# Attention head phase re-paced by one step, with merged Vector-engine evacuations for q, v, the softmax denominators and the activation-quant scale

A Trainium2 kernel in raw Bass for eight cores, reviewed for correctness before it was run.

## The reference

~~~python
import numpy as np
import jax
import jax.numpy as jnp
def _softmax(x, axis=-1):
    return jax.nn.softmax(x, axis=axis)
def _gelu(x):
    return jax.nn.gelu(x, approximate=True)
def _silu(x):
    return jax.nn.silu(x)
def _sigmoid(x):
    return jax.nn.sigmoid(x)
def _layernorm(x, axis=-1, eps=1e-5):
    m = jnp.mean(x, axis=axis, keepdims=True)
    v = jnp.var(x, axis=axis, keepdims=True)
    return (x - m) / jnp.sqrt(v + eps)
def _scatter_add(tgt, idx, src, axis=0):
    return tgt.at[idx].add(src)
def _segment_sum(src, seg, n):
    return jax.ops.segment_sum(src, seg, n)
kernel_name = 'mk_prb_d1_jaxref_1024_a08d0b'
def setup_inputs(seed: int = 0):
    np.random.seed(seed)
    _w = jnp.asarray
    def _L0_attn_setup():
        import jax, jax.numpy as jnp
        import numpy as np
        NUM_HEADS = 16
        PAD_ID = 0.0
        key = jax.random.key(seed)
        ks = jax.random.split(key, 9)
        B, T, C = (2, 2048, 1024)
        x = jax.random.normal(ks[0], (B, T, C), dtype=jnp.float32)
        lim = (6.0 / (C + C)) ** 0.5
        def w(k):
            return jax.random.uniform(k, (C, C), dtype=jnp.float32, minval=-lim, maxval=lim)
        def b(k):
            return jax.random.uniform(k, (C,), dtype=jnp.float32)
        return {'x': x, 'wq_w': w(ks[1]), 'wq_b': b(ks[2]), 'wk_w': w(ks[3]), 'wk_b': b(ks[4]), 'wv_w': w(ks[5]), 'wv_b': b(ks[6]), 'wo_w': w(ks[7]), 'wo_b': b(ks[8])}
    _L0_attn_in = _L0_attn_setup()
    def _L0_ffn_setup():
        import jax, jax.numpy as jnp
        import numpy as np
        B, S, D_MODEL, D_HIDDEN = (4, 2048, 1024, 4096)
        def act_quant(x):
            scale = 127.0 / jnp.clip(jnp.max(jnp.abs(x), axis=-1, keepdims=True), 1e-05)
            return jnp.clip(jnp.round(x * scale), -128, 127) / scale
        def weight_quant(w):
            scale = 1.0 / jnp.clip(jnp.mean(jnp.abs(w)), 1e-05)
            return jnp.clip(jnp.round(w * scale), -1, 1) / scale
        def bit_linear(x, w):
            xq = x + jax.lax.stop_gradient(act_quant(x) - x)
            wq = w + jax.lax.stop_gradient(weight_quant(w) - w)
            return jnp.einsum('bsd,hd->bsh', xq, wq)
        def depthwise_conv1d(x_bcl, w, b):
            y = jax.lax.conv_general_dilated(x_bcl, w, window_strides=(1,), padding=[(1, 1)], dimension_numbers=('NCH', 'OIH', 'NCH'), feature_group_count=x_bcl.shape[1])
            return y + b[None, :, None]
        key = jax.random.key(seed)
        ks = jax.random.split(key, 5)
        lim1 = 1.0 / np.sqrt(D_MODEL)
        lim2 = 1.0 / np.sqrt(D_HIDDEN)
        limc = 1.0 / np.sqrt(3.0)
        return {'x': jax.random.normal(ks[0], (B, S, D_MODEL), dtype=jnp.float32), 'w1': jax.random.uniform(ks[1], (D_HIDDEN, D_MODEL), jnp.float32, -lim1, lim1), 'conv_w': jax.random.uniform(ks[2], (D_HIDDEN, 1, 3), jnp.float32, -limc, limc), 'conv_b': jax.random.uniform(ks[3], (D_HIDDEN,), jnp.float32, -limc, limc), 'w2': jax.random.uniform(ks[4], (D_MODEL, D_HIDDEN), jnp.float32, -lim2, lim2)}
    _L0_ffn_in = _L0_ffn_setup()
    _d = {
        "L0_attn_x": _L0_attn_in["x"],
        "L0_attn_wq_w": _L0_attn_in["wq_w"],
        "L0_attn_wq_b": _L0_attn_in["wq_b"],
        "L0_attn_wk_w": _L0_attn_in["wk_w"],
        "L0_attn_wk_b": _L0_attn_in["wk_b"],
        "L0_attn_wv_w": _L0_attn_in["wv_w"],
        "L0_attn_wv_b": _L0_attn_in["wv_b"],
        "L0_attn_wo_w": _L0_attn_in["wo_w"],
        "L0_attn_wo_b": _L0_attn_in["wo_b"],
        "L0_ffn_w1": _L0_ffn_in["w1"],
        "L0_ffn_conv_w": _L0_ffn_in["conv_w"],
        "L0_ffn_conv_b": _L0_ffn_in["conv_b"],
        "L0_ffn_w2": _L0_ffn_in["w2"],
    }
    _x0 = _d["L0_attn_x"]
    _d["L0_attn_x"] = jax.random.normal(jax.random.fold_in(jax.random.key(seed), 1), (8, 2048, 1024), dtype=_x0.dtype)
    del _x0
    return _d
def reference(L0_attn_x, L0_attn_wq_w, L0_attn_wq_b, L0_attn_wk_w, L0_attn_wk_b, L0_attn_wv_w, L0_attn_wv_b, L0_attn_wo_w, L0_attn_wo_b, L0_ffn_w1, L0_ffn_conv_w, L0_ffn_conv_b, L0_ffn_w2):
    def _L0_attn_ref(x, wq_w, wq_b, wk_w, wk_b, wv_w, wv_b, wo_w, wo_b):
        import jax, jax.numpy as jnp
        import numpy as np
        NUM_HEADS = 16
        PAD_ID = 0.0
        B, T, C = x.shape
        H = NUM_HEADS
        Dh = C // H
        scale = Dh ** (-0.5)
        q = (x @ wq_w.T + wq_b).reshape(B, T, H, Dh)
        k = (x @ wk_w.T + wk_b).reshape(B, T, H, Dh)
        v = (x @ wv_w.T + wv_b).reshape(B, T, H, Dh)
        scores = jnp.einsum('bthd,bshd->bhts', q, k) * scale
        key_mask = (x[:, :, 0] != PAD_ID)[:, None, None, :]
        scores = jnp.where(key_mask, scores, -jnp.inf)
        attn = jax.nn.softmax(scores, axis=-1)
        out = jnp.einsum('bhts,bshd->bthd', attn, v).reshape(B, T, C)
        return out @ wo_w.T + wo_b
    def _L0_ffn_ref(x, w1, conv_w, conv_b, w2):
        import jax, jax.numpy as jnp
        import numpy as np
        B, S, D_MODEL, D_HIDDEN = (4, 2048, 1024, 4096)
        def act_quant(x):
            scale = 127.0 / jnp.clip(jnp.max(jnp.abs(x), axis=-1, keepdims=True), 1e-05)
            return jnp.clip(jnp.round(x * scale), -128, 127) / scale
        def weight_quant(w):
            scale = 1.0 / jnp.clip(jnp.mean(jnp.abs(w)), 1e-05)
            return jnp.clip(jnp.round(w * scale), -1, 1) / scale
        def bit_linear(x, w):
            xq = x + jax.lax.stop_gradient(act_quant(x) - x)
            wq = w + jax.lax.stop_gradient(weight_quant(w) - w)
            return jnp.einsum('bsd,hd->bsh', xq, wq)
        def depthwise_conv1d(x_bcl, w, b):
            y = jax.lax.conv_general_dilated(x_bcl, w, window_strides=(1,), padding=[(1, 1)], dimension_numbers=('NCH', 'OIH', 'NCH'), feature_group_count=x_bcl.shape[1])
            return y + b[None, :, None]
        h = bit_linear(x, w1)
        h = depthwise_conv1d(h.transpose(0, 2, 1), conv_w, conv_b)
        h = h.transpose(0, 2, 1)
        h = jax.nn.silu(h)
        return bit_linear(h, w2)
    x = L0_attn_x
    xn = _layernorm(x, axis=-1)
    x = x + _L0_attn_ref(xn, L0_attn_wq_w, L0_attn_wq_b, L0_attn_wk_w, L0_attn_wk_b, L0_attn_wv_w, L0_attn_wv_b, L0_attn_wo_w, L0_attn_wo_b) + _L0_ffn_ref(xn, L0_ffn_w1, L0_ffn_conv_w, L0_ffn_conv_b, L0_ffn_w2)
    return x
~~~

## The kernel before

This version passed the check below.

Parts that the change does not touch are left out, as marked.

~~~python
import numpy as np
import ml_dtypes
from contextlib import ExitStack
import concourse.bass as bass
import concourse.mybir as mybir
from concourse.bass_utils import run_bass_kernel_spmd
from concourse.alu_op_type import AluOpType as OP
F32 = mybir.dt.float32
BF16 = mybir.dt.bfloat16
FP8 = mybir.dt.float8e4
I32 = mybir.dt.int32
RSEED = float(0x5F3759DF)
AF = mybir.ActivationFunctionType
AX = mybir.AxisListType.X
T, C, H, DH, DF = 2048, 1024, 16, 64, 4096
NT = T // 128
NCH = C // 128
NJC = DF // 128
NHP = H // 2
QB = 512
NQB = T // QB
TBS = 512
NTB = T // TBS
M32 = 12582912.0
M64 = 6755399441055744.0
EPS = 1e-5
# ... lines 27 to 29 left out
NP = 5
NB1 = 4
def _build():
    nc = bass.Bass("TRN2", target_bir_lowering=False)
    def din(name, shape, dt=F32):
        return nc.dram_tensor(name, list(shape), dt, kind="ExternalInput").ap()
# ... lines 36 to 45 left out
    out_d = nc.dram_tensor("out", [T, C], F32, kind="ExternalOutput").ap()
    w1q_d = nc.dram_tensor("w1q_stage", [NJC // 2, 128, 2048], FP8, kind="Internal").ap()
    w2q_d = nc.dram_tensor("w2q_stage", [NJC // 2, 128, 2048], FP8, kind="Internal").ap()
    res_d = nc.dram_tensor("res_stage", [T, C], F32, kind="Internal").ap()
    st = ExitStack()
    E = st.enter_context
    semn, cnt = {}, {}
    def sem(name):
        if name not in semn:
            semn[name] = E(nc.semaphore(name))
# ... lines 56 to 62 left out
    identf = E(nc.sbuf_tensor("identf_s", [128, 128], F32))
    identb = E(nc.sbuf_tensor("identb_s", [128, 128], BF16))
    ones128 = E(nc.sbuf_tensor("ones128_s", [128, 128], F32))
    bqc = E(nc.sbuf_tensor("bqc", [128, 8], F32))
    bkc = E(nc.sbuf_tensor("bkc", [128, 8], F32))
    bvc = E(nc.sbuf_tensor("bvc", [128, 8], F32))
    cws = E(nc.sbuf_tensor("cws", [128, 96], F32))
    cwe = E(nc.sbuf_tensor("cwe_s", [128, 192], F32))
    cbc = E(nc.sbuf_tensor("cbc", [128, 32], F32))
    meff = E(nc.sbuf_tensor("meff", [128, 1], F32))
    meffneg = E(nc.sbuf_tensor("meffneg", [128, 1], F32))
    keep = E(nc.sbuf_tensor("keep", [128, 16], F32))
    negm = E(nc.sbuf_tensor("negm", [128, 16], F32))
    rstd = E(nc.sbuf_tensor("rstd", [128, 16], F32))
    nmr = E(nc.sbuf_tensor("nmr", [128, 16], F32))
    mvar = E(nc.sbuf_tensor("mvar", [128, 2 * 16], F32))
    mvv = mvar.ap().rearrange("p (t k) -> p t k", k=2)
    ln_w = E(nc.sbuf_tensor("ln_w", [128, 4 * 4], F32))
    shc = E(nc.sbuf_tensor("shc", [128, 16], F32))
    bst = E(nc.sbuf_tensor("bst", [128, 2 * 12], F32))
    wsum = E(nc.sbuf_tensor("wsum", [128, 2 * 32], F32))
    sw = E(nc.sbuf_tensor("sw", [128, 2], F32))
    mw = E(nc.sbuf_tensor("mw", [128, 2], F32))
    tiny = E(nc.sbuf_tensor("tiny", [128, 16], F32))
    mx4 = E(nc.sbuf_tensor("mx4", [128, 4], F32))
    rc4 = E(nc.sbuf_tensor("rc4", [128, 4], F32))
    rden = E(nc.sbuf_tensor("rden", [128, 8], F32))
    xqT = E(nc.sbuf_tensor("xqT", [128, NCH * 2048], BF16))
    xqTv = xqT.ap().rearrange("p (c t) -> p c t", c=NCH)
    att = ExitStack()
    A = att.enter_context
    xnT = A(nc.sbuf_tensor("xnT", [128, NCH * 2048], BF16))
    xnTv = xnT.ap().rearrange("p (c t) -> p c t", c=NCH)
    wv_sb = A(nc.sbuf_tensor("wv_sb", [128, 2 * 4096], BF16))
    wqk = A(nc.sbuf_tensor("wqk", [128, 4 * 1024], BF16))
    g_xh = nc.sbuf_tensor("xhead", [128, 8 * 1024], F32); xh = g_xh.__enter__()
    g_xh.__exit__(None, None, None)
    ctx = A(nc.sbuf_tensor("ctx", [128, NCH * 2048], BF16))
    ctxv = ctx.ap().rearrange("p (c t) -> p c t", c=NCH)
    strm = A(nc.sbuf_tensor("strm", [128, 4 * 1024], F32))
    g_z8 = nc.sbuf_tensor("z8", [128, 4 * 1024], FP8); z8 = g_z8.__enter__()
    g_z8.__exit__(None, None, None)
    qbuf = A(nc.sbuf_tensor("qbuf", [128, 2 * 1024], BF16))
    kT = A(nc.sbuf_tensor("kroll", [128, 2 * 2048], BF16))
    kTv = kT.ap().rearrange("p (s t) -> p s t", s=2)
    qz = A(nc.sbuf_tensor("qz", [128, 4 * 1024], BF16))
    v_sb = A(nc.sbuf_tensor("v_sb", [128, NT * H * 65], BF16))
    v_v = v_sb.ap().rearrange("p (t h d) -> p t h d", t=NT, h=H)
    probs = A(nc.sbuf_tensor("probs", [128, NP * 1024], BF16))
    cn = A(nc.sbuf_tensor("cn", [128, 2 * 512], BF16))
    cnv = cn.ap().rearrange("p (s q d) -> p s q d", s=2, q=4)
    psV = A(nc.psum_tensor("psV", [128, 1024], F32))
    psQ = A(nc.psum_tensor("psQ", [128, 1024], F32))
    psS = A(nc.psum_tensor("psS", [128, 2048], F32))
    blk = E(nc.Block())
    def on(engname, fn):
        getattr(blk, engname)(fn)
    def w_src(ch):
        if ch < W1CH:
            r, h = ch // 4, ch % 4
            return w1_d[r * 128:(r + 1) * 128, h * 1024:(h + 1) * 1024]
        return w2_d[(ch - W1CH) * 128:(ch - W1CH + 1) * 128, :]
    NW = W1CH + W2CH
    NIT = NHP * NQB
    NSTEP = NIT * NT
    HS = NT - 5
    jobs = []
    head_after = {i: [] for i in range(NT + 1)}
    for i in range(1, NT + 1):
        if i % 4 == 0:
            head_after[i].append(("k", 0, i // 4 - 1))
        if i == 4:
            head_after[i].append(("q", 0, 0))
        if i == 14:
            head_after[i].append(("q", 1, 0))
        head_after[i].append(("v", i - 1, 0))
        jobs += head_after[i]
    strm_items = []
    for n in range(NT):
        strm_items += [("w", ch) for ch in range(4 * n, 4 * n + 4)] + [("x", n)]
    strm_items.insert(strm_items.index(("x", NT - 1)), ("m", 0))
    strm_items += [("gap", 0)] + [("z", ch) for ch in range(NW)]
    part_us = {"w": [1.2], "x": [0.9, 1.2, 0.9, 1.8], "m": [0.3], "gap": [5.0],
               "z": [0.8, 0.8, 0.9]}
    evac_us = {"k": 0.75, "q": 1.55, "v": 0.6, "t": 0.75, "x": 0.65, "m": 1.0}
    norm_us = 1.5
    n_pieces = {"k": 8, "q": 8, "v": 8, "t": 1, "x": 1, "m": 1}
    last_piece = {k: n - 1 for k, n in n_pieces.items()}
    piece_cost = {"k": 1.0, "q": 1.0, "v": 0.55, "t": 0.3, "x": 0.3, "m": 0.5}
    evac_steps = {"k": 2, "q": 3, "v": 2, "t": 2, "x": 2, "m": 2}
    cap_full = [1.2, 2.4, 2.4, 0.6, 0.6] + [2.0] * 11
    cap_less = [1.0, 2.0, 2.0, 0.4, 0.4] + [1.2] * 11
    due = {}
    for it in range(NIT):
        hp, s0 = it // NQB, it * NT
        big = [("v", (2 * it + m) % NT, 1 + (2 * it + m) // NT) for m in range(2)
               if 2 * it + m < 3 * NT]
        if hp < NHP - 1:
            big.insert(0, ("k", hp + 1, it % NQB))
        if it < NIT - 2:
            big.insert(1 if it >= 4 else 0, ("q", it + 2, 0))
        for m, job in enumerate(big):
            due[job] = max(HS + 1, s0 + (0, 4, 8, 10)[m])
        if it >= 1:
            due[("t", it - 1, 0)] = s0 + 5
    def place_jobs():
        pieces = {i: [] for i in range(NSTEP)}
        wait_list = sorted(due, key=lambda jb: due[jb])
        ends, kinds = [-9, -9], ["v", "v"]
        cur, nxt, credit = None, 0, 0
        for step in range(HS, NSTEP):
            cap = cap_full if step < 25 * NT else cap_less
            credit = min(credit + cap[step % NT], 4.0)
            while credit > 0.3:
                if cur is None:
                    ready = [jb for jb in wait_list if due[jb] <= step]
                    if not ready or step < ends[-2] + evac_steps[kinds[-2]]:
# ... lines 180 to 186 left out
                if nxt == n_pieces[cur[0]]:
                    ends.append(step)
                    kinds.append(cur[0])
                    cur = None
        assert cur is None and not wait_list, (cur, wait_list)
        return pieces
    step_pieces = place_jobs()
# ... lines 194 to 232 left out
    NJOB = len(jobs)
    J_QKV = max(n for n, j in enumerate(jobs) if j[0] in "kqv") + 1
    J_X = max(n for n, j in enumerate(jobs) if j[0] == "x") + 1
# ... lines 236 to 239 left out
    LNG = [(0, 2), (2, 4), (4, 8), (8, 12), (12, 16)]
# ... lines 241 to 248 left out
    def a_sync(q):
# ... lines 250 to 255 left out
        def z_store(ch):
# ... lines 257 to 259 left out
            if ch < W1CH:
# ... lines 261 to 263 left out
                src = src.rearrange("p (j m) -> p j m", j=4)
            else:
                m = ch - W1CH
                dst = w2q_d[m // 2, :, (m % 2) * 1024:(m % 2 + 1) * 1024]
            q.dma_start(out=dst, in_=src).then_inc(sem(f"wqst{b}"), 16)
        for n, (kind, m) in enumerate(loads):
            b = n % 4
            if n >= 4:
                q.wait_ge(sem("sm_done"), n - 3)
            src = x_d[m * 128:(m + 1) * 128, :] if kind == "x" else w_src(m)
            q.dma_start(out=strm[:, b * 1024:(b + 1) * 1024],
                        in_=src).then_inc(sem(f"sm_l{b}"), 16)
            if n >= 4 and loads[n - 4][0] == "z":
                z_store(loads[n - 4][1])
        for ch in range(NW - 4, NW):
            z_store(ch)
    on("sync", a_sync)
    WQST = 16 * (NW // 4)
    def a_gload(g):
        g.memset(qz[:], 0.0).then_inc(sem("qz0"), 1)
        g.wait_ge(sem("x_l1"), 16)
        g.dma_start(out=wv_sb[:, 0:2048], in_=wv_d[0]).then_inc(sem("wv_l0"), 16)
        gv = [0]
        def dep(instr):
            instr.then_inc(sem("gv"), 1)
            gv[0] += 1
            g.wait_ge(sem("gv"), gv[0])
        def rsqrt(p):
            i0, i1 = LNG[p]
            cols = slice(i0, i1)
            ve, y, a, b = (ln_w[:, 4 * k:4 * k + i1 - i0] for k in range(4))
            g.wait_ge(sem("ln_v"), i1)
            dep(g.tensor_scalar(ve, mvv[:, cols, 1], EPS, None, OP.add))
            dep(g.tensor_scalar(y.bitcast(I32), ve.bitcast(I32), -0.5, RSEED, OP.mult, OP.add))
            for r in range(3):
                dep(g.tensor_tensor(a, y, y, OP.mult))
                dep(g.tensor_tensor(b, a, ve, OP.mult))
                dep(g.tensor_scalar(a, b, -0.5, 1.5, OP.mult, OP.add))
                if r < 2:
                    dep(g.tensor_tensor(y, y, a, OP.mult))
            dep(g.tensor_tensor(rstd[:, cols], y, a, OP.mult))
            dep(g.tensor_scalar(negm[:, cols], mvv[:, cols, 0], -1.0, None, OP.mult))
            g.tensor_tensor(nmr[:, cols], negm[:, cols], rstd[:, cols],
                            OP.mult).then_inc(sem("ln_s"), 1)
        for p in range(len(LNG)):
            rsqrt(p)
# ... lines 310 to 323 left out
        for hp in range(2, NHP):
            o = (hp % 2) * 2048
            g.wait_ge(sem("pq_pe"), jidx[("k", hp - 2, 3)] + 1)
            g.wait_ge(sem("pq_pe"), jidx[("q", 4 * (hp - 2) + 3, 0)] + 1)
            g.dma_start(out=wqk[:, o + 1024:o + 2048], in_=wk_d[hp]).then_inc(
                sem(f"wk_l{hp % 2}"), 16)
            g.dma_start(out=wqk[:, o:o + 1024], in_=wq_d[hp]).then_inc(
                sem(f"wq_l{hp % 2}"), 16)
    on("gpsimd", a_gload)
    def a_scalar_consts(s):
        s.dma_start(out=identb[:], in_=idb_d[:]).then_inc(sem("cstb"), 16)
        for dst, src in [(bqc[:], bq_d[:]), (bkc[:], bk_d[:])]:
            s.dma_start(out=dst, in_=src).then_inc(sem("cstq"), 16)
    on("scalar", a_scalar_consts)
    CST = 16 * 6
    def a_scalar(s):
# ... lines 340 to 350 left out
        def tile_evac(i):
            for half in range(2):
                n = 2 * i + half
                s.wait_ge(sem("ln_t"), n + 1)
                s.activation(out=xnTv[:, 4 * half:4 * half + 4, i * 128:(i + 1) * 128],
                             in_=psS[:, 1024 + half * 512:1536 + half * 512].rearrange(
                                 "p (c t) -> p c t", c=4),
                             func=AF.Identity).then_inc(sem("ln_e"), 1)
        def exps(i):
            s.wait_ge(sem("p_s"), i + 1)
            if i >= NP:
                s.wait_ge(sem("p_pv"), i - NP + 1)
            b = 0 if i < HS else i % 2
            s.activation(out=probs[:, (i % NP) * 1024:(i % NP + 1) * 1024],
                         in_=psS[:, b * 1024:(b + 1) * 1024],
                         func=AF.Exp, scale=0.125, bias=-B0).then_inc(sem("p_e"), 1)
        for i in range(NT):
            norm(i)
            if i >= 1:
                tile_evac(i - 1)
            if i >= 6:
                exps(i - 6)
        tile_evac(NT - 1)
        for i in range(NT - 6, NSTEP):
            exps(i)
    on("scalar", a_scalar)
    def a_tensor(t):
        t.wait_ge(sem("cstb"), 16)
        def tile_transpose(i):
            t.wait_ge(sem("ln_x"), i + 1)
            b = i % 2
            for half in range(2):
                if i >= 1:
                    t.wait_ge(sem("ln_e"), 2 * i + half - 1)
                for j in range(4):
                    c = 4 * half + j
# ... lines 387 to 390 left out
                mm.then_inc(sem("ln_t"), 1)
        def piece(job, p):
            kind, a, b = job
            if p == 0 and jidx[job] >= 2:
                t.wait_ge(sem("pq_ev"), jidx[job] - 1)
            ps = slot(job)
            if kind == "k":
                if p == 0:
# ... lines 399 to 401 left out
                o = (a % 2) * 2048 + 1024 + p * 128
                mm = t.matmul(ps, wqk[:, o:o + 128], xnTv[:, p, b * 512:(b + 1) * 512],
                              start=(p == 0), stop=(p == 7))
            elif kind == "q":
                hp, qb = a // NQB, a % NQB
                if p == 0:
                    t.wait_ge(sem(f"wq_l{hp % 2}"), 16 * (hp // 2 + 1))
                    if hp == 0:
                        t.wait_ge(sem("ln_e"), 8 * (qb + 1))
                o = (hp % 2) * 2048 + p * 128
                mm = t.matmul(ps, wqk[:, o:o + 128], xnTv[:, p, qb * 512:(qb + 1) * 512],
                              start=(p == 0), stop=(p == 7))
            elif kind == "v":
                if p == 0:
                    t.wait_ge(sem(f"wv_l{b}"), 16)
                    if b == 0:
                        t.wait_ge(sem("ln_e"), 2 * (a + 1))
                mm = t.matmul(ps[:, 0:256], xnTv[:, p, a * 128:(a + 1) * 128],
                              wv_sb[:, b * 2048 + p * 256:b * 2048 + (p + 1) * 256],
                              start=(p == 0), stop=(p == 7))
            elif kind == "t":
                t.wait_ge(sem("cn_w"), 2 * (a + 1))
                for j in range(4):
                    mm = t.matmul(ps[:, j * 128:(j + 1) * 128], cnv[:, a % 2, j, :], identb[:],
                                  start=True, stop=True)
            elif kind == "x":
                t.wait_ge(sem("xq_w"), a + 1)
                for j in range(4):
                    o = (a % 2) * 1024 + (4 * b + j) * 128
                    mm = t.matmul(ps[:, j * 128:(j + 1) * 128], qbuf[:, o:o + 128], identb[:],
                                  start=True, stop=True)
            else:
                t.wait_ge(sem("ws_r"), 1)
                mm = t.matmul(ps[:, 0:2], ones128[:], tiny[:, 2:4], start=True, stop=True)
            if p == last_piece[kind]:
                mm.then_inc(sem("pq_pe"), 1)
        def scores(g):
            it, kc = divmod(g, NT)
            hp = it // NQB
            if 1 <= g < HS:
                t.wait_ge(sem("p_e"), g)
            elif g == HS:
                t.wait_ge(sem("ln_e"), 2 * NT)
            elif g > HS:
                t.wait_ge(sem("p_e"), g - 1)
            b = 0 if g < HS else g % 2
            if kc == 0:
                t.wait_ge(sem("pq_ev"), jidx[("q", it, 0)] + 1)
            if it % NQB == 0 and kc % 4 == 0:
                t.wait_ge(sem("pq_ev"), jidx[("k", hp, kc // 4)] + 1)
            for hh in range(2):
                mm = t.matmul(psS[:, b * 1024 + hh * 512:b * 1024 + (hh + 1) * 512],
                              kTv[:, hp % 2, kc * 128:(kc + 1) * 128],
                              qz[:, (it % 4) * 1024 + hh * 512:(it % 4) * 1024 + (hh + 1) * 512],
                              start=True, stop=True)
            mm.then_inc(sem("p_s"), 1)
        def pv(g):
            it, kc = divmod(g, NT)
            hp = it // NQB
            t.wait_ge(sem("p_e"), g + 1)
            if it % NQB == 0:
                t.wait_ge(sem("pq_ev"), jidx[("v", kc, hp // 2)] + 1)
            for hh in range(2):
                if kc == 0 and it >= 1:
                    t.wait_ge(sem("cn_w"), 2 * (it - 1) + hh + 1)
                for qt in range(4):
                    o = (g % NP) * 1024 + hh * 512 + qt * 128
                    mm = t.matmul(psV[:, hh * 512 + qt * 65:hh * 512 + (qt + 1) * 65],
                                  probs[:, o:o + 128], v_v[:, kc, 2 * hp + hh, :],
                                  start=(kc == 0 and qt == 0), stop=(kc == NT - 1),
                                  skip_group_check=True)
            mm.then_inc(sem("p_pv"), 1)
        for i in range(NT + 1):
            if i < NT:
                tile_transpose(i)
            if i >= 7:
                pv(i - 7)
            for job in head_after[i]:
                for p in range(8):
                    piece(job, p)
            if i >= 5:
                scores(i - 5)
        for i in range(HS, NSTEP):
            if i + 1 < NSTEP:
                scores(i + 1)
            for job, p in step_pieces[i]:
                piece(job, p)
            for g in pv_at[i]:
                pv(g)
        for g in pv_at[NSTEP]:
            pv(g)
    on("tensor", a_tensor)
    def a_vector(v):
        v.memset(tiny[:, 4:5], 1.0).then_inc(sem("p0v"), 1)
        v.wait_ge(sem("p0v"), 1)
        v.tensor_scalar(tiny[:, 0:1], tiny[:, 4:5], 2.0 ** -30, 1.0,
                        OP.add, OP.subtract).then_inc(sem("p0v"), 1)
        v.wait_ge(sem("p0v"), 2)
        v.tensor_scalar(tiny[:, 1:2], tiny[:, 0:1], 2.0 ** 30, None,
                        OP.mult).then_inc(sem("p0v"), 1)
        v.wait_ge(sem("p0v"), 3)
        v.tensor_scalar(meff[:], tiny[:, 1:2], M64, M32,
                        OP.mult, OP.add).then_inc(sem("p0v"), 1)
        v.wait_ge(sem("p0v"), 4)
        v.tensor_scalar(meffneg[:], meff[:], -1.0, None, OP.mult).then_inc(sem("p0v"), 1)
        v.wait_ge(sem("p0v"), 5)
        dv = [0]
        def dep(instr):
            instr.then_inc(sem("dv"), 1)
            dv[0] += 1
        def stats(i):
            b = i % 8
# ... lines 514 to 516 left out
            v.bn_stats(c(0, 6), xt[:, 0:512])
            dep(v.bn_stats(c(6, 12), xt[:, 512:1024]))
            v.wait_ge(sem("dv"), dv[0])
            dep(v.bn_aggr(mvar[:, 2 * i:2 * i + 2], c(0, 12)))
            v.wait_ge(sem("dv"), dv[0])
            v.tensor_scalar(keep[:, i:i + 1], xt[:, 0:1], mvar[:, 2 * i:2 * i + 1], 0.0,
                            OP.subtract, OP.not_equal).then_inc(sem("ln_v"), 1)
        def evac(job):
            kind, a, b = job
            ps = slot(job)
            v.wait_ge(sem("pq_pe"), jidx[job] + 1)
            if kind == "k":
                if a >= 2:
                    v.wait_ge(sem("p_s"), 64 * (a - 1))
                v.tensor_scalar(kTv[:, a % 2, b * 512:(b + 1) * 512], ps, bkc[:, a:a + 1], None,
                                OP.add).then_inc(sem("pq_ev"), 1)
            elif kind == "q":
                hp, o = a // NQB, (a % 4) * 1024
                if a == 0:
                    v.wait_ge(sem("qz0"), 1)
                if a >= 4:
                    v.wait_ge(sem("p_s"), NT * (a - 3))
                v.tensor_scalar(qz[0:64, o:o + 512], ps[0:64, :], bqc[0:64, hp:hp + 1], None,
                                OP.add)
                v.tensor_scalar(qz[64:128, o + 512:o + 1024], ps[64:128, :],
                                bqc[64:128, hp:hp + 1], None, OP.add).then_inc(sem("pq_ev"), 1)
            elif kind == "v":
                v.tensor_scalar(v_v[:, a, 4 * b:4 * b + 4, 0:64],
                                ps[:, 0:256].rearrange("p (h d) -> p h d", h=4),
                                keep[:, a:a + 1], None, OP.mult)
                v.tensor_copy(v_v[:, a, 4 * b:4 * b + 4, 64:65],
                              keep[:, a:a + 1].unsqueeze(1).to_broadcast([128, 4, 1])
                              ).then_inc(sem("pq_ev"), 1)
            elif kind == "t":
                hp, qb = a // NQB, a % NQB
                v.tensor_scalar(ctxv[:, hp, qb * 512:(qb + 1) * 512], ps, bvc[:, hp:hp + 1], None,
                                OP.add).then_inc(sem("pq_ev"), 1)
            elif kind == "x":
                v.tensor_copy(xqTv[:, 4 * b:4 * b + 4, a * 128:(a + 1) * 128],
                              ps.rearrange("p (c t) -> p c t", c=4)).then_inc(sem("pq_ev"), 1)
            else:
                v.tensor_scalar(mw[:], ps[:, 0:2], 1.0 / (C * DF), 1e-5,
                                OP.mult, OP.max).then_inc(sem("pq_ev"), 1)
                v.wait_ge(sem("pq_ev"), jidx[job] + 1)
                v.reciprocal(sw[:], mw[:])
                v.tensor_scalar(cws[:], cws[:], mw[:, 0:1], None, OP.mult)
                v.tensor_scalar(cwe[:], cwe[:], mw[:, 0:1], None,
                                OP.mult).then_inc(sem("wmv"), 1)
        def norm(it):
            s2 = it % 2
            v.wait_ge(sem("p_pv"), NT * (it + 1))
            if it >= 2:
                v.wait_ge(sem("pq_pe"), jidx[("t", it - 2, 0)] + 1)
            for hh in range(2):
                acc_v = psV[:, hh * 512:hh * 512 + 260].rearrange("p (q d) -> p q d", q=4)
                dep(v.reciprocal(rden[:, 4 * hh:4 * hh + 4], acc_v[:, :, 64:65].rearrange(
                    "p q d -> p (q d)")))
            for hh in range(2):
                acc_v = psV[:, hh * 512:hh * 512 + 260].rearrange("p (q d) -> p q d", q=4)
                v.wait_ge(sem("dv"), dv[0] - 1 + hh)
                v.tensor_tensor(cnv[:, s2, :, hh * 64:(hh + 1) * 64], acc_v[:, :, 0:64],
                                rden[:, 4 * hh:4 * hh + 4].unsqueeze(2).to_broadcast([128, 4, 64]),
                                OP.mult).then_inc(sem("cn_w"), 1)
        def strm_wait(e):
            n = lidx[e]
            v.wait_ge(sem(f"sm_l{n % 4}"), 16 * (n // 4 + 1))
        def strm_task(kind, n, part):
            if kind == "w":
                strm_wait((kind, n))
                v.reduce_sum(wsum[:, n:n + 1], strm_slot((kind, n)), axis=AX,
                             apply_absolute_value=True).then_inc(sem("sm_done"), 1)
            elif kind == "x":
                xt = strm_slot((kind, n))
                if part == 0:
                    strm_wait((kind, n))
                    v.tensor_scalar(xt, xt, negm[:, n:n + 1], rstd[:, n:n + 1],
                                    OP.add, OP.mult).then_inc(sem("xq_a"), 1)
                elif part == 1:
                    v.wait_ge(sem("xq_a"), 2 * n + 1)
                    dep(v.reduce_max(tiny[:, 5:6], xt, axis=AX, apply_absolute_value=True))
                elif part == 2:
                    v.wait_ge(sem("dv"), dv[0])
                    dep(v.tensor_scalar(tiny[:, 6:7], tiny[:, 5:6], 1e-5, None, OP.max))
                    v.wait_ge(sem("dv"), dv[0])
                    v.tensor_scalar(tiny[:, 7:8], tiny[:, 6:7], 1.0 / 127.0, None, OP.mult)
                    dep(v.reciprocal(tiny[:, 8:9], tiny[:, 6:7]))
                    v.wait_ge(sem("dv"), dv[0])
                    dep(v.tensor_scalar(tiny[:, 9:10], tiny[:, 8:9], 127.0, None, OP.mult))
                else:
                    v.wait_ge(sem("dv"), dv[0])
                    v.tensor_scalar(xt, xt, tiny[:, 9:10], meff[:, 0:1],
                                    OP.mult, OP.add).then_inc(sem("xq_a"), 1)
                    v.wait_ge(sem("xq_a"), 2 * n + 2)
                    if n < 2:
                        v.wait_ge(sem("ln_t"), 2 * NT)
                    else:
                        v.wait_ge(sem("pq_pe"), jidx[("x", n - 2, 1)] + 1)
                    xqv = v.tensor_scalar(qbuf[:, (n % 2) * 1024:(n % 2 + 1) * 1024], xt,
                                          meffneg[:, 0:1], tiny[:, 7:8], OP.add, OP.mult)
                    xqv.then_inc(sem("xq_w"), 1)
                    v.engine_nop().then_inc(sem("sm_done"), 1)
            elif kind == "m":
                v.wait_ge(sem("sm_done"), lidx[("w", NW - 1)] + 1)
                v.reduce_sum(tiny[:, 2:3], wsum[:, 0:W1CH], axis=AX)
                v.reduce_sum(tiny[:, 3:4], wsum[:, W1CH:NW], axis=AX).then_inc(sem("ws_r"), 1)
            else:
                wt = strm_slot((kind, n))
                if part == 0:
                    strm_wait((kind, n))
                    v.wait_ge(sem("wmv"), 1)
                    sc = sw[:, 0:1] if n < W1CH else sw[:, 1:2]
                    v.tensor_scalar(wt, wt, sc, 1.0, OP.mult, OP.min).then_inc(sem("wz"), 1)
                elif part == 1:
                    v.wait_ge(sem("wz"), 2 * n + 1)
                    v.tensor_scalar(wt, wt, -1.0, meff[:, 0:1],
                                    OP.max, OP.add).then_inc(sem("wz"), 1)
                else:
                    v.wait_ge(sem("wz"), 2 * n + 2)
                    if n < 4:
                        v.wait_ge(sem("pq_pe"), J_X)
                    else:
                        v.wait_ge(sem(f"wqst{n % 4}"), 16 * (n // 4))
                    v.tensor_scalar(z8[:, (n % 4) * 1024:(n % 4 + 1) * 1024], wt,
                                    meffneg[:, 0:1], None, OP.add, saturate=False).then_inc(
                                        sem("wqv"), 1)
                    v.engine_nop().then_inc(sem("sm_done"), 1)
        for i in range(NT + 6):
            if i < NT:
                stats(i)
            if i == 5:
                v.wait_ge(sem("cstq"), 16 * 2)
            if 5 <= i:
                for job in head_after[i - 5]:
                    evac(job)
        v.wait_ge(sem("cst"), CST)
        for i in range(HS, NSTEP):
            it, s = divmod(i, NT)
            if s == 1 and it >= 1:
                norm(it - 1)
            for kind, n, part in step_strm[i]:
                strm_task(kind, n, part)
            for job in step_jobs[i]:
                evac(job)
        norm(NIT - 1)
        evac(("t", NIT - 1, 0))
    on("vector", a_vector)
    att.close()
    psA = E(nc.psum_tensor("psA", [128, 2048], F32))
    psC = E(nc.psum_tensor("psC", [128, 1536], F32))
    psX = E(nc.psum_tensor("psX", [128, 512], F32))
    NHR = 52
    NHQ = 4
    NB2 = 6
    LAG = 6
    LAG_END = 10
    NPAIR = (NTB - 1) * NJC
    NM2 = NPAIR + NJC
    R_END = NPAIR - LAG_END
# ... lines 675 to 681 left out
    NPT = 12
    m1_after = [range(2 + (5 * ti + 1) // 2, 2 + (5 * ti + 6) // 2) for ti in range(NPT)]
    assert m1_after[NPT - 1].stop == NJC
    g_wo = nc.sbuf_tensor("wo_bf", [128, 8 * 1024], BF16); wo_bf = g_wo.__enter__()
    g_wo.__exit__(None, None, None)
    hq = E(nc.sbuf_tensor("hq", [128, NHQ * 512], BF16))
    w2q_sb = E(nc.sbuf_tensor("w2q_sb", [128, NB2 * 2048], FP8))
    xarea = E(nc.sbuf_tensor("xarea", [128, 4 * 1024], F32))
# ... lines 690 to 692 left out
    w1q_sb = E(nc.sbuf_tensor("w1q_sb", [128, NB1 * 2048], FP8))
    ab = E(nc.sbuf_tensor("ab", [128, 4 * 512], F32))
    u_sb = E(nc.sbuf_tensor("u_sb", [128, 3 * 512], F32))
    shb_sb = E(nc.sbuf_tensor("shb_sb", [128, 512], F32))
    h_act = E(nc.sbuf_tensor("h_act", [128, NHR * 512], F32))
    amw = E(nc.sbuf_tensor("amw", [128, 2 * 512], F32))
    dg = amw[:, 512:1024]
    edge = E(nc.sbuf_tensor("edge", [128, NJC * 6], F32))
# ... lines 701 to 738 left out
    PJWO = val("pj_wo")
    def p5_gpsimd(g):
        g.wait_ge(sem("pj_bob"), 16)
        for ti in range(NT):
            b = ti % 3
            g.wait_ge(sem(f"pj_xl{b}"), 16 * (ti // 3 + 1))
            g.tensor_tensor(xb[:, b * 1024:(b + 1) * 1024],
                            xb[:, b * 1024:(b + 1) * 1024], bob,
                            OP.add).then_inc(sem("pj_xb"), 1)
        for r in range(NM2):
            g.wait_ge(sem("f_chs"), min(r // NJC, NTB - 1) + 1)
            if r >= 2:
                g.wait_ge(sem("f_q"), r - 1)
            g.tensor_tensor(h_unit(r), h_unit(r), shb_unit(r), OP.mult).then_inc(sem("f_qa"), 1)
    on("gpsimd", p5_gpsimd)
    def p5_scalar(s):
# ... lines 755 to 799 left out
        NG = NTB * NJC
# ... lines 801 to 812 left out
    def p5_tensor(t):
# ... lines 814 to 879 left out
        def chain_rows(tb):
# ... lines 881 to 884 left out
            mm.then_inc(sem("f_chb"), 1)
        t.wait_ge(sem("p_e"), NSTEP)
        mm1(0, 0)
        j_t = ("t", NIT - 1, 0)
        t.wait_ge(sem("pq_ev"), jidx[j_t] - 1)
        t.wait_ge(sem("cn_w"), 2 * NIT)
        for j in range(4):
# ... lines 892 to 894 left out
        mm1(0, 1)
        t.wait_ge(sem("pq_ev"), NJOB)
        t.wait_ge(sem("pj_wo"), PJWO)
        for ti in range(NPT):
# ... lines 899 to 955 left out
    def p5_vector(v):
        v.wait_ge(sem("wmv"), 1)
        def evac(ti):
            b = ti % 3
            for co in range(2):
# ... lines 961 to 964 left out
                v.tensor_tensor(dst, psA[:, (n % 4) * 512:(n % 4) * 512 + 512], dst,
                                OP.add).then_inc(sem("pj_ev"), 1)
        def conv(tb, jc):
            g = tb * NJC + jc
# ... lines 969 to 971 left out
            if tb == 0:
                v.wait_ge(sem("f_m1"), g + 1)
                v.tensor_tensor(edge[:, jc * 6:jc * 6 + 6], psX[:, jc * 6:jc * 6 + 6],
                                cwe[:, jc * 6:jc * 6 + 6], OP.mult).then_inc(sem("f_e"), 1)
            v.wait_ge(sem("f_c1"), g + 1)
            v.scalar_tensor_tensor(ua[:, 1:512], ps[:, 0:511], cws[:, jc * 3:jc * 3 + 1],
                                   ua[:, 1:512], OP.mult, OP.add).then_inc(sem("f_o2"), 1)
            v.wait_ge(sem("f_o2"), g + 1)
            tap3 = v.scalar_tensor_tensor(ua[:, 0:511], ps[:, 1:512],
# ... lines 981 to 984 left out
            else:
# ... lines 986 to 988 left out
                v.tensor_tensor(ua[:, 511:512], ua[:, 511:512],
                                edge[:, jc * 6 + 1:jc * 6 + 2], OP.add).then_inc(sem("f_cv"), 1)
        def amax(tb, p):
            n = tb * 16 + p
# ... lines 993 to 998 left out
            else:
                v.wait_ge(sem("f_am"), n)
                v.tensor_tensor(amw[:], amw[:], pair, OP.max).then_inc(sem("f_am"), 1)
        def amax_fold(tb):
            v.wait_ge(sem("f_am"), 16 * tb + 16)
            v.tensor_tensor(amw[:, 0:512], amw[:, 0:512], amw[:, 512:1024],
                            OP.max).then_inc(sem("f_cha"), 1)
        def chain(tb):
            v.wait_ge(sem("f_cht"), tb + 1)
            v.reduce_max(mx4[:], psX[:, 0:512].rearrange("p (j t) -> p j t", j=4),
                         axis=AX).then_inc(sem("f_v"), 1)
            v.wait_ge(sem("f_v"), 4 * tb + 1)
            v.tensor_scalar(mx4[:], mx4[:], 1e-5, None, OP.max).then_inc(sem("f_v"), 1)
            v.wait_ge(sem("f_v"), 4 * tb + 2)
            v.reciprocal(rc4[:], mx4[:]).then_inc(sem("f_v"), 1)
            v.tensor_scalar(shc[:, tb * 4:tb * 4 + 4], mx4[:], 1.0 / 127.0, mw[:, 1:2],
                            OP.mult, OP.mult).then_inc(sem("f_v"), 1)
            v.wait_ge(sem("f_v"), 4 * tb + 4)
            for j in range(4):
                v.tensor_scalar(dg[:, j * 128:(j + 1) * 128], identf[:], rc4[:, j:j + 1],
                                127.0, OP.mult, OP.mult).then_inc(sem("f_chd"), 1)
        def rnd(r):
            v.wait_ge(sem("f_qa"), r + 1)
            if r >= NHQ:
                v.wait_ge(sem("f_m2"), r - NHQ + 1)
            v.tensor_scalar(hq_unit(r), h_unit(r), meff[:, 0:1], meffneg[:, 0:1],
                            OP.add, OP.add).then_inc(sem("f_q"), 1)
        def finals(k):
            tb, half = k // 2, k % 2
            for j in range(4):
# ... lines 1029 to 1039 left out
                v.scalar_tensor_tensor(osl, gbank(k, j), shc[:, ti:ti + 1], osl,
                                       OP.mult, OP.add).then_inc(sem("f_fin"), 1)
        for ti in range(NPT + 1):
            for jc in (m1_after[ti - 1] if ti >= 1 else range(2)):
# ... lines 1044 to 1178 left out
_NC_CACHE = [None]
def kernel(L0_attn_x, L0_attn_wq_w, L0_attn_wq_b, L0_attn_wk_w, L0_attn_wk_b,
# ... lines 1181 to 1200 left out
    cwe = f32(np.tile(cw.reshape(128, 32, 3)[:, :, (0, 2)], (1, 1, 3)).reshape(128, 192))
# ... lines 1202 to 1216 left out
~~~

## The change

The change shortens Vector-engine work in the attention phase and loosens the software pipeline at its start. One masked `scalar_tensor_tensor` writes the block-diagonal q operand, replacing two half-partition writes over a pre-zeroed buffer. The keep column of v is written once per token tile, both heads' denominators are inverted in one instruction, and the quantisation scale takes two instructions fewer. Scores, exponentials and PV in the head each start one tile later and head evacuations two tiles later, with `HS` and the scheduler's cost table adjusted to match.

~~~diff
--- before.py
+++ after.py
@@ -76,8 +76,9 @@
     rstd = E(nc.sbuf_tensor("rstd", [128, 16], F32))
     nmr = E(nc.sbuf_tensor("nmr", [128, 16], F32))
     mvar = E(nc.sbuf_tensor("mvar", [128, 2 * 16], F32))
     mvv = mvar.ap().rearrange("p (t k) -> p t k", k=2)
+    hmask = E(nc.sbuf_tensor("hmask", [128, 2], F32))
     ln_w = E(nc.sbuf_tensor("ln_w", [128, 4 * 4], F32))
     shc = E(nc.sbuf_tensor("shc", [128, 16], F32))
     bst = E(nc.sbuf_tensor("bst", [128, 2 * 12], F32))
     wsum = E(nc.sbuf_tensor("wsum", [128, 2 * 32], F32))
@@ -124,15 +125,15 @@
         return w2_d[(ch - W1CH) * 128:(ch - W1CH + 1) * 128, :]
     NW = W1CH + W2CH
     NIT = NHP * NQB
     NSTEP = NIT * NT
-    HS = NT - 5
+    HS = NT - 6
     jobs = []
     head_after = {i: [] for i in range(NT + 1)}
     for i in range(1, NT + 1):
         if i % 4 == 0:
             head_after[i].append(("k", 0, i // 4 - 1))
-        if i == 4:
+        if i == 5:
             head_after[i].append(("q", 0, 0))
         if i == 14:
             head_after[i].append(("q", 1, 0))
         head_after[i].append(("v", i - 1, 0))
@@ -141,12 +142,12 @@
     for n in range(NT):
         strm_items += [("w", ch) for ch in range(4 * n, 4 * n + 4)] + [("x", n)]
     strm_items.insert(strm_items.index(("x", NT - 1)), ("m", 0))
     strm_items += [("gap", 0)] + [("z", ch) for ch in range(NW)]
-    part_us = {"w": [1.2], "x": [0.9, 1.2, 0.9, 1.8], "m": [0.3], "gap": [5.0],
+    part_us = {"w": [1.2], "x": [0.9, 1.2, 0.5, 1.8], "m": [0.3], "gap": [5.0],
                "z": [0.8, 0.8, 0.9]}
-    evac_us = {"k": 0.75, "q": 1.55, "v": 0.6, "t": 0.75, "x": 0.65, "m": 1.0}
-    norm_us = 1.5
+    evac_us = {"k": 0.75, "q": 1.2, "v": 0.5, "t": 0.75, "x": 0.65, "m": 1.0}
+    norm_us = 1.3
     n_pieces = {"k": 8, "q": 8, "v": 8, "t": 1, "x": 1, "m": 1}
     last_piece = {k: n - 1 for k, n in n_pieces.items()}
     piece_cost = {"k": 1.0, "q": 1.0, "v": 0.55, "t": 0.3, "x": 0.3, "m": 0.5}
     evac_steps = {"k": 2, "q": 3, "v": 2, "t": 2, "x": 2, "m": 2}
@@ -279,9 +280,13 @@
             z_store(ch)
     on("sync", a_sync)
     WQST = 16 * (NW // 4)
     def a_gload(g):
-        g.memset(qz[:], 0.0).then_inc(sem("qz0"), 1)
+        for h in range(2):
+            for m in range(2):
+                g.memset(hmask[64 * m:64 * m + 64, h:h + 1],
+                         1.0 if h == m else 0.0).then_inc(sem("hmask"), 1)
+        g.wait_ge(sem("hmask"), 4)
         g.wait_ge(sem("x_l1"), 16)
         g.dma_start(out=wv_sb[:, 0:2048], in_=wv_d[0]).then_inc(sem("wv_l0"), 16)
         gv = [0]
         def dep(instr):
@@ -367,12 +372,12 @@
         for i in range(NT):
             norm(i)
             if i >= 1:
                 tile_evac(i - 1)
-            if i >= 6:
-                exps(i - 6)
+            if i >= 7:
+                exps(i - 7)
         tile_evac(NT - 1)
-        for i in range(NT - 6, NSTEP):
+        for i in range(NT - 7, NSTEP):
             exps(i)
     on("scalar", a_scalar)
     def a_tensor(t):
         t.wait_ge(sem("cstb"), 16)
@@ -441,8 +446,9 @@
             if 1 <= g < HS:
                 t.wait_ge(sem("p_e"), g)
             elif g == HS:
                 t.wait_ge(sem("ln_e"), 2 * NT)
+                t.wait_ge(sem("p_e"), HS)
             elif g > HS:
                 t.wait_ge(sem("p_e"), g - 1)
             b = 0 if g < HS else g % 2
             if kc == 0:
@@ -473,15 +479,15 @@
             mm.then_inc(sem("p_pv"), 1)
         for i in range(NT + 1):
             if i < NT:
                 tile_transpose(i)
-            if i >= 7:
-                pv(i - 7)
+            if i >= 8:
+                pv(i - 8)
             for job in head_after[i]:
                 for p in range(8):
                     piece(job, p)
-            if i >= 5:
-                scores(i - 5)
+            if i >= 6:
+                scores(i - 6)
         for i in range(HS, NSTEP):
             if i + 1 < NSTEP:
                 scores(i + 1)
             for job, p in step_pieces[i]:
@@ -531,23 +537,27 @@
                 v.tensor_scalar(kTv[:, a % 2, b * 512:(b + 1) * 512], ps, bkc[:, a:a + 1], None,
                                 OP.add).then_inc(sem("pq_ev"), 1)
             elif kind == "q":
                 hp, o = a // NQB, (a % 4) * 1024
-                if a == 0:
-                    v.wait_ge(sem("qz0"), 1)
                 if a >= 4:
                     v.wait_ge(sem("p_s"), NT * (a - 3))
-                v.tensor_scalar(qz[0:64, o:o + 512], ps[0:64, :], bqc[0:64, hp:hp + 1], None,
-                                OP.add)
-                v.tensor_scalar(qz[64:128, o + 512:o + 1024], ps[64:128, :],
-                                bqc[64:128, hp:hp + 1], None, OP.add).then_inc(sem("pq_ev"), 1)
+                if a == 0:
+                    v.wait_ge(sem("hmask"), 4)
+                v.scalar_tensor_tensor(
+                    qz[:, o:o + 1024].rearrange("p (h t) -> p h t", h=2),
+                    ps.unsqueeze(1).to_broadcast([128, 2, 512]), bqc[:, hp:hp + 1],
+                    hmask[:].unsqueeze(2).to_broadcast([128, 2, 512]),
+                    OP.add, OP.mult).then_inc(sem("pq_ev"), 1)
             elif kind == "v":
-                v.tensor_scalar(v_v[:, a, 4 * b:4 * b + 4, 0:64],
+                ev = v.tensor_scalar(v_v[:, a, 4 * b:4 * b + 4, 0:64],
                                 ps[:, 0:256].rearrange("p (h d) -> p h d", h=4),
                                 keep[:, a:a + 1], None, OP.mult)
-                v.tensor_copy(v_v[:, a, 4 * b:4 * b + 4, 64:65],
-                              keep[:, a:a + 1].unsqueeze(1).to_broadcast([128, 4, 1])
-                              ).then_inc(sem("pq_ev"), 1)
+                if b == 0:
+                    v.tensor_copy(v_v[:, a, :, 64:65],
+                                  keep[:, a:a + 1].unsqueeze(1).to_broadcast([128, H, 1])
+                                  ).then_inc(sem("pq_ev"), 1)
+                else:
+                    ev.then_inc(sem("pq_ev"), 1)
             elif kind == "t":
                 hp, qb = a // NQB, a % NQB
                 v.tensor_scalar(ctxv[:, hp, qb * 512:(qb + 1) * 512], ps, bvc[:, hp:hp + 1], None,
                                 OP.add).then_inc(sem("pq_ev"), 1)
@@ -566,15 +576,13 @@
             s2 = it % 2
             v.wait_ge(sem("p_pv"), NT * (it + 1))
             if it >= 2:
                 v.wait_ge(sem("pq_pe"), jidx[("t", it - 2, 0)] + 1)
+            dep(v.reciprocal(rden[:].rearrange("p (h q) -> p h q", h=2),
+                             psV.ap().rearrange("p (h c) -> p h c", h=2)[:, :, 64:260:65]))
             for hh in range(2):
                 acc_v = psV[:, hh * 512:hh * 512 + 260].rearrange("p (q d) -> p q d", q=4)
-                dep(v.reciprocal(rden[:, 4 * hh:4 * hh + 4], acc_v[:, :, 64:65].rearrange(
-                    "p q d -> p (q d)")))
-            for hh in range(2):
-                acc_v = psV[:, hh * 512:hh * 512 + 260].rearrange("p (q d) -> p q d", q=4)
-                v.wait_ge(sem("dv"), dv[0] - 1 + hh)
+                v.wait_ge(sem("dv"), dv[0])
                 v.tensor_tensor(cnv[:, s2, :, hh * 64:(hh + 1) * 64], acc_v[:, :, 0:64],
                                 rden[:, 4 * hh:4 * hh + 4].unsqueeze(2).to_broadcast([128, 4, 64]),
                                 OP.mult).then_inc(sem("cn_w"), 1)
         def strm_wait(e):
@@ -595,14 +603,12 @@
                     v.wait_ge(sem("xq_a"), 2 * n + 1)
                     dep(v.reduce_max(tiny[:, 5:6], xt, axis=AX, apply_absolute_value=True))
                 elif part == 2:
                     v.wait_ge(sem("dv"), dv[0])
-                    dep(v.tensor_scalar(tiny[:, 6:7], tiny[:, 5:6], 1e-5, None, OP.max))
+                    dep(v.tensor_scalar(tiny[:, 7:8], tiny[:, 5:6], 1e-5, 1.0 / 127.0,
+                                        OP.max, OP.mult))
                     v.wait_ge(sem("dv"), dv[0])
-                    v.tensor_scalar(tiny[:, 7:8], tiny[:, 6:7], 1.0 / 127.0, None, OP.mult)
-                    dep(v.reciprocal(tiny[:, 8:9], tiny[:, 6:7]))
-                    v.wait_ge(sem("dv"), dv[0])
-                    dep(v.tensor_scalar(tiny[:, 9:10], tiny[:, 8:9], 127.0, None, OP.mult))
+                    dep(v.reciprocal(tiny[:, 9:10], tiny[:, 7:8]))
                 else:
                     v.wait_ge(sem("dv"), dv[0])
                     v.tensor_scalar(xt, xt, tiny[:, 9:10], meff[:, 0:1],
                                     OP.mult, OP.add).then_inc(sem("xq_a"), 1)
@@ -639,15 +645,15 @@
                     v.tensor_scalar(z8[:, (n % 4) * 1024:(n % 4 + 1) * 1024], wt,
                                     meffneg[:, 0:1], None, OP.add, saturate=False).then_inc(
                                         sem("wqv"), 1)
                     v.engine_nop().then_inc(sem("sm_done"), 1)
-        for i in range(NT + 6):
+        for i in range(NT + 8):
             if i < NT:
                 stats(i)
-            if i == 5:
+            if i == 7:
                 v.wait_ge(sem("cstq"), 16 * 2)
-            if 5 <= i:
-                for job in head_after[i - 5]:
+            if 7 <= i:
+                for job in head_after[i - 7]:
                     evac(job)
         v.wait_ge(sem("cst"), CST)
         for i in range(HS, NSTEP):
             it, s = divmod(i, NT)
~~~

## The check

The check is the build for the chip, then a run in the instruction-level simulator with its race detector on. The run must end, and the outputs must be finite and agree with the reference within bounds. The ways it can end:

A. it passes
B. a data race: two accesses to the same memory (SBUF, PSUM or DRAM) that nothing orders, a PSUM bank conflict among them
C. a semaphore race: a wait that different increments can meet, or an increment or clear that is not ordered with a wait and can change what the wait sees
D. deadlock or hang: instructions wait on each other for ever, whether the build finds the cycle, the simulator stops, or the run times out
E. NaN or inf turns up in an output or on the way
F. wrong values: finite, but they differ from the reference by more than the check allows
G. a read of memory that was never written or still holds another tile's data, or an access out of bounds
H. the build refuses the kernel: no space, an operand or instruction that the hardware rules do not allow, or a check of the builder such as low-precision accumulation
I. the chip stops the program with an error

## The review, before the run

**Score banks around `HS`.** `HS` is now 10, which is even. Scores 0..9 use half 0 of `psS`, score 10 uses half 0 again (`g % 2`), and score 11 is the first in half 1.
- Before, `g == HS` was 11 and landed in half 1, so the `ln_e` wait alone was enough. Now score 10 overwrites what exp 9 reads. The added `t.wait_ge(sem("p_e"), HS)` covers exactly that.
- Score 11 overwrites the transpose banks. Tensor already waited for `ln_e` 2*NT at score 10.
- Score 12 waits `p_e` 11, which is exp 10. `exps` picks its half by the same rule.

**Coverage of indices.**
- Head scores run 0..10 for i = 6..16, and the step loop continues with `scores(i + 1)` from 11.
- Exps run 0..8 in the loop and then from `NT - 7` = 9.
- Head PV runs 0..8, so `pv_at` must begin at 9 = `HS - 1`. It began at 10 = `HS - 1` before. Its definition is not shown. A literal bound there would lose PV 9, and `p_pv` would then come up one short.

**Head deadlock.** Vector now evacuates `head_after[i - 7]`, and `range(NT + 8)` reaches index 16.
- `stats(8)` reuses x slot 0 and so presumably needs norm 0. `stats(15)` needs norm 7.
- Norm 7 needs `tile_evac(5)`, hence transpose 5. That needs Tensor trip 4, whose last job waits for the third evacuation (v2, Vector trip 10).
- Score 0 on Tensor trip 6 needs q0, which is evacuated on Vector trip 12. That trip needs only norm 4 and Tensor trip 5.
- q0 on trip 5 needs `ln_e` 8, which is `tile_evac(3)` in Scalar trip 4.
- Exp 8 needs `p_pv` 4, which is PV 3 on Tensor trip 11. Exp 9 needs `p_pv` 5, from trip 12. No cycle appears.

**q evacuation.** The result is `(ps + bqc) * hmask`, with mask column h equal to one on partitions 64h..64h+63. This reproduces the old block layout and writes all 1024 columns, so the memset is no longer needed.
- Four gpsimd increments meet the wait for 4, and later q jobs follow in Vector order.
- Slot reuse is held by `p_s` at `NT * (a - 3)`.
- There is one PSUM tensor input, one SBUF tensor input and two free dims. All operands start at partition 0, and the operand order matches the existing `scalar_tensor_tensor` calls.

**v evacuation.** At b = 0 the copy writes column 64 for all 16 heads of tile a, before any PV reads that tile. Later jobs write only 0:64 of their own four heads. Exactly one `pq_ev` increment per job remains on either branch.

**Denominators.** `64:260:65` selects 64, 129, 194 and 259 in each half, and `rden` is viewed as (h, q), matching the later `4 * hh` slices. All PV of the iteration has finished by the `p_pv` wait. `dep` now counts once, and both products wait for `dv[0]`. The next PV writes each bank only after that bank's `cn_w`. One Vector instruction may read several PSUM banks, as the Trainium skill's Advanced Engine Details page allows.

**Quant scale.** `tiny[:, 7:8]` is max(amax, 1e-5)/127 and `tiny[:, 9:10]` is its reciprocal. Each step is separated by `dv`. The scale shifts by ulps at most, so only a rare rounding tie can move. Columns 6 and 8 have no other visible reader.

**Space.** `hmask` adds 8 bytes per partition. The attention phase totals about 209,000 of roughly 212,992 usable bytes. The tail phase is not fully visible, but it only shifts by the same amount.

**Cost table.** Lower costs pack streamed tasks earlier. `z` part 2 blocks Vector on `pq_pe` reaching `J_X`. If it ran ahead of an evacuation that Tensor needs first, the two would lock. The 5.0 us `gap` item separates them, and the changes of 0.1 to 0.4 us are small against it.

The least trusted place is the unseen schedule: `pv_at` under the new `HS`, and the placement of x and z work. Next comes the stepped slice on a PSUM view.

A 83%, B 3%, C 1%, D 6%, E 1%, F 2%, G 1%, H 3%, I 0%.

Forecast: A

## The result

The version passed the check. It also gave the right result on a Trainium2 chip.

## An earlier try

An earlier version of this change failed with a data race:

~~~text
RaceCondition: Serialization hazard (Pool instruction with Q7 core 0 writing SBUF partitions 64-79 then Pool instruction with Q7 core 4 writing SBUF partitions 64-79): the earlier instruction is Pool instruction #8 and engine Pool is only synchronized with Pool instructions through #4 when the current instruction issues; two Q7 cores both reading, or both writing, the same 16 SBUF partitions at the same time can corrupt data and hang the Pool engine (seen on trn2 hardware). Make the Pool engine wait for the earlier instruction's completion before it issues the current one.
Earlier instruction:
I-487 :  PL Memset out=[dt.float32@hmask_set+129:[[2, 64], [1, 1]]] mode=Const constant=1065353216  update:S[hmask]++1
Current instruction:
I-491 :  PL TensorScalarPtr out=[dt.float32@ln_w_set:[[16, 128], [1, 2]]] in=[dt.float32@mvar_set+1:[[32, 128], [2, 2]], 0.00001] op0=AluOpType.add reverse0=False op1=AluOpType.bypass reverse1=False apply_transpose=False is_tensor_scalar_addr=False is_scalar_tensor_tensor=False is_tensor_tensor_scan=False negate_second_output=False  update:S[gv]++1
~~~

From that version to this one:

~~~diff
--- before.py
+++ after.py
@@ -279,18 +279,19 @@
         for ch in range(NW - 4, NW):
             z_store(ch)
     on("sync", a_sync)
     WQST = 16 * (NW // 4)
     def a_gload(g):
         for h in range(2):
             for m in range(2):
                 g.memset(hmask[64 * m:64 * m + 64, h:h + 1],
                          1.0 if h == m else 0.0).then_inc(sem("hmask"), 1)
+        g.wait_ge(sem("hmask"), 4)
         g.wait_ge(sem("x_l1"), 16)
         g.dma_start(out=wv_sb[:, 0:2048], in_=wv_d[0]).then_inc(sem("wv_l0"), 16)
         gv = [0]
         def dep(instr):
             instr.then_inc(sem("gv"), 1)
             gv[0] += 1
             g.wait_ge(sem("gv"), gv[0])
         def rsqrt(p):
             i0, i1 = LNG[p]
@@ -440,18 +441,19 @@
             if p == last_piece[kind]:
                 mm.then_inc(sem("pq_pe"), 1)
         def scores(g):
             it, kc = divmod(g, NT)
             hp = it // NQB
             if 1 <= g < HS:
                 t.wait_ge(sem("p_e"), g)
             elif g == HS:
                 t.wait_ge(sem("ln_e"), 2 * NT)
+                t.wait_ge(sem("p_e"), HS)
             elif g > HS:
                 t.wait_ge(sem("p_e"), g - 1)
             b = 0 if g < HS else g % 2
             if kc == 0:
                 t.wait_ge(sem("pq_ev"), jidx[("q", it, 0)] + 1)
             if it % NQB == 0 and kc % 4 == 0:
                 t.wait_ge(sem("pq_ev"), jidx[("k", hp, kc // 4)] + 1)
             for hh in range(2):
                 mm = t.matmul(psS[:, b * 1024 + hh * 512:b * 1024 + (hh + 1) * 512],
~~~

## Which parts matter

Each of these was run through the same check:

- the change without its part at lines 283 to 374 (from `g.memset(qz[:], 0.0).then_inc(sem("qz0"), 1)`) of the kernel before: deadlocked ("DeadlockException: Deadlock detected! / simulate(): machine quiescent with 5 timeline(s) still parked — deadlock: /   core 0 I-10699: parked on SemWait { wait: SyncWait { sync_type: semaphore, id: 146, ant_name: Some("hmask"), wait_mode: sem_ge_imm, wait_value: Some(4), wait_reg: None }, receive_overhead_ns: 11 }")
- the change without its part at lines 482 to 549 (from `if i >= 5:`) of the kernel before: deadlocked ("DeadlockException: Deadlock detected! / simulate(): machine quiescent with 5 timeline(s) still parked — deadlock: /   core 0 I-10706: parked on SemWait { wait: SyncWait { sync_type: semaphore, id: 146, ant_name: Some("qz0"), wait_mode: sem_ge_imm, wait_value: Some(1), wait_reg: None }, receive_overhead_ns: 11 }")
- the change without its part at lines 570 to 649 (from `for hh in range(2):`) of the kernel before: passed the check

## Why

**Pool mask writes.** The mask is written by four memsets, two of them on `hmask[64 * m:64 * m + 64, h:h + 1]` with m = 1. The earlier try raced here.

The message names a memset of 1.0 at `hmask_set+129`. With two columns per partition that is partition 64, column 1, so h = m = 1, the last of the four. The current instruction writes two columns of `ln_w` from `mvar_set+1`. That is the first operation of `rsqrt(0)`, because `LNG[0]` is `(0, 2)`.

The two write different bytes. They clash because, by the message, Q7 core 0 serves partitions 64-79 for the memset that starts at partition 64, while core 4 serves them for the full-height instruction. The Trainium skill's GPSIMD Engine Reference says Pool program order is no barrier between cores.

`g.wait_ge(sem("hmask"), 4)` in `a_gload` closes it: four increments, one per memset, before the next full-height Pool instruction in `a_gload`. The old `g.memset(qz[:], 0.0)` started at partition 0, covered all 128, and passed without such a wait.

**Score 10.** `HS` moved from 11 to 10, so score `HS` now falls in half 0 of `psS`, where exp 9 reads.
- On Scalar, `tile_evac(NT - 1)` stands before exp 9, so `ln_e` at 32 does not imply that exp 9 has finished.
- PV 8, earlier on the same Tensor trip, waits on the exponentials for no more than `p_e` 9, which is exp 8.
- `t.wait_ge(sem("p_e"), HS)` waits for exp 9 itself. Score 11 goes to half 1, already freed by `ln_e` 2*NT. Score 12 waits for `p_e` 11, exp 10.

By reading, leaving out this wait lets the matmul overwrite half 0 under exp 9. The earlier try lacked it too but stopped at the Pool hazard, so its removal alone was not run.

**Mask and q evacuation belong together.** Two runs show this by name.
- With the Pool memsets left out, Vector stands at `v.wait_ge(sem("hmask"), 4)` before the first q evacuation. The increments that would release it stood at the head of `a_gload` and no longer exist. No engine holds the semaphore back; nothing raises it.
- With the new evacuation left out, Vector waits for `qz0` at 1 in the old branch. The memset that raised it is gone from `a_gload`.

Both left-out ranges also cover other edits: the start of `exps` in the first, the start of head scores and the v evacuation in the second. Those runs say nothing about these.

**v keep column.** The b = 0 job writes column 64 of all `H` heads of its tile. PV reads a tile only after that tile's v job for its head group, and Vector runs b = 0 first. A copy still limited to four heads would leave twelve columns never written (not run). Each branch still gives one `pq_ev` increment.

**Denominators.** One `dep` replaces two, and both products wait for `dv[0]`. Keeping the old `dv[0] - 1 + hh` would let the first product start before the single reciprocal was done (not run).

**What was not needed.** The run without lines 570 to 649 passed. The merged reciprocal, the shorter scale computation and the two extra tiles of evacuation lag are therefore not needed to pass the check. Either form of the scale stays within bounds.

**Not settled.** `pv_at` and part of the job placement are left out of the listing; only the pass speaks for them. How close the cost table comes to a schedule that locks was not run.

## On a chip

The chip gave the right result, but one right run does not prove that every order is enforced, since the skill's GPSIMD page describes the cross-core hazard as one of timing between cores that program order does not synchronise. The tool message says that harm from this kind of clash was seen on trn2 hardware. Whether the shorter Vector work saves time on the chip is shown by nothing above.

## The review in hindsight

The forecast was right. The deciding step was the walk over the `psS` halves: it saw that `HS` had become even, that score 10 "overwrites what exp 9 reads", and that the added `p_e` wait covers this. The head deadlock walk also agrees with the pass.

There is one real gap. On the mask's semaphore the review says only "Four gpsimd increments meet the wait for 4, and later q jobs follow in Vector order." That treats the semaphore as a Pool-to-Vector matter. The wait that `a_gload` itself makes on `hmask` is never discussed, although the earlier try raced without it. The code showed part of the reason: two memsets start at partition 64, and the following Pool arithmetic covers all 128 partitions. That a different core then serves the same partitions is stated by the earlier try's message, not by the code. The 3% for a data race was therefore not closed at the place where a race had been possible.

The review put least trust in the unseen schedule and then the stepped PSUM slice. No run above faulted either one, and the version passed both with the stepped slice and with that part left out.

## What to carry to other kernels

When a full-height Pool instruction is replaced by partial ones that start at another partition, check that Pool itself waits for them before its next instruction on those partitions, even if the bytes differ; the earlier try's message gives the rule for two cores both reading or both writing the same 16 partitions. When a buffer's preparation moves to a new semaphore, check that the increment and the wait change together, since either half alone deadlocked here.
